# Pipelined attention, cross-attention and feed-forward layers over a batch of sequences

A Trainium2 kernel in raw Bass, and a series of changes to it. Each change is traced through the code, then its result is given.

The kernel splits 4 × 1024 rows into 16 chunks and runs them through a software pipeline: in pass n the engines work on chunk n in `pre`, head group n − 4 in the max stage, head group n − 5 in attention, chunk n − 9 in `mid`, n − 10 in `cross` and n − 11 in `last`. `walk` issues each pass as 32 slots on every engine, and `share` decides how many steps of the `last`, `cross` and pre/mid chains fall into each slot. PE does the matmuls and transposes, ACT the exponentials and copies out of PSUM, the DVE the maxima, normalisation and feed-forward products, Pool the biases, reciprocal roots and bf16 splits, and SP the loads and stores. Intermediate results travel through DRAM scratch tensors such as `q2_s`, `o1_s` and `o2_s`. Counting semaphores that start at `ON` and grow by a fixed amount per chunk or head group order the engines and the DMAs.

## The inputs

The reference program's inputs, by name, type and shape:

~~~text
x: float32 [4, 1024, 256]
ctx_1024: float32 [4, 154, 256]
L0_xattn_Wq1: float32 [256, 256]
L0_xattn_Wkv1: float32 [256, 512]
L0_xattn_Wo1: float32 [256, 256]
L0_xattn_bo1: float32 [256]
L0_xattn_Wq2: float32 [256, 256]
L0_xattn_Wkv2: float32 [256, 512]
L0_xattn_Wo2: float32 [256, 256]
L0_xattn_bo2: float32 [256]
L0_xattn_Wff1: float32 [256, 2048]
L0_xattn_bff1: float32 [2048]
L0_xattn_Wff2: float32 [1024, 256]
L0_xattn_bff2: float32 [256]
L0_xattn_ln1_s: float32 [256]
L0_xattn_ln1_b: float32 [256]
L0_xattn_ln2_s: float32 [256]
L0_xattn_ln2_b: float32 [256]
L0_xattn_ln3_s: float32 [256]
L0_xattn_ln3_b: float32 [256]
L1_xattn_Wq: float32 [256, 256]
L1_xattn_bq: float32 [256]
L1_xattn_Wk: float32 [256, 256]
L1_xattn_bk: float32 [256]
L1_xattn_Wv: float32 [256, 256]
L1_xattn_bv: float32 [256]
~~~

## The kernel

This version passes the check below. Parts that the changes do not touch are left out, as marked.

~~~python
from contextlib import ExitStack
import concourse.bass as bass
from concourse import mybir
F32 = mybir.dt.float32
BF16 = mybir.dt.bfloat16
ALU = mybir.AluOpType
ACT = mybir.ActivationFunctionType
AX_X = mybir.AxisListType.X
P = 128
B, S, D = 4, 1024, 256
H, DH = 16, 16
KD = D // P
CTX = 154
CT = CTX // 2
NCT = B * 2
CH = 256
TT = CH // P
NCH = B * S // CH
G = 4
W = P // G
NG = B * H // G
QH, QW = 2, 512
KT = S // P
STEPS = QH * KT
SLOTS = 2 * STEPS
NQ = S // P
PAIRS = G * NQ
FF = 4 * D
FM = FF // P
EPS = 1e-5
SCALE = 64 ** -0.5
GELU_A = 1.702
PART_AT = ((0, 1, 2), (2, 1, 0))
STACK = ((0, 1, 0), (1, 2, 2))
ROWS = 6 * DH
SHIFT = 2
MAX_LAG, ATT_LAG, MID_LAG, CROSS_LAG, LAST_LAG = 4, 5, 9, 10, 11
PRE_STEPS, MID_STEPS, CROSS_STEPS, LAST_STEPS = 8, 9, 36, 27
PRE_AT, CROSS_AT, LAST_AT = (1, 3, 20), (0, 0, 24), (1, 1, 32)
CROSS_LOAD, DEN_LOAD, DEN_INV, LAST_LOAD = 26, 25, 27, 29
SUB = 3
MAX_FROM, MAX_MID, MAX_END, MAX_TURN = 4, 14, 29, 29
MAX_EARLY = 21
def stages(n):
    return (n < NCH,) + tuple(0 <= n - lag < NCH for lag in (MAX_LAG, ATT_LAG, MID_LAG, CROSS_LAG, LAST_LAG))
ON = 1
SEGMENTS = [(0, 4), (4, 6), (6, 8), (8, 10), (10, 12), (12, 16), (16, 20), (20, 22), (22, 24), (24, 26), (26, 27)]
def share(total, slot, at):
    if slot < at[0] or total == 0:
        return 0
    return 1 + min(total - 1, max(0, -(-(total - 1) * (slot + 1 - at[1]) // (at[2] - at[1]))))
def max_tiles(at):
    place = at + 1 - SUB * MAX_FROM
    early, late = SUB * (MAX_MID - MAX_FROM), SUB * (MAX_END - MAX_MID)
    if place <= early:
        return max(0, -(-MAX_EARLY * place // early))
    return min(2 * PAIRS, MAX_EARLY - (MAX_EARLY - 2 * PAIRS) * (place - early) // late)
def xattn_kernel(nc, t, out):
    ctx = ExitStack()
    with ctx:
        def sb(name, shape, dt=F32):
            return ctx.enter_context(nc.sbuf_tensor(name, shape, dt))
        def ps(name, shape):
            return ctx.enter_context(nc.psum_tensor(name, shape, F32))
        def sem(name):
            return ctx.enter_context(nc.semaphore(name))
        parts_s = nc.dram_tensor("parts_s", (2, B * P * 3, KD, S), BF16).ap()
        v_s = nc.dram_tensor("v_s", (B * S, H * W), F32).ap()
        o1_s = nc.dram_tensor("o1_s", (B * H * W, S), F32).ap()
        q2_s = nc.dram_tensor("q2_s", (NCH * P * 3, KD, CH), BF16).ap()
        o2_s = nc.dram_tensor("o2_s", (NCH * H * W, CH), F32).ap()
        k2_s = nc.dram_tensor("k2_s", (P * 3, B, KD * CTX), BF16).ap()
        v2_s = nc.dram_tensor("v2_s", (B * CTX, H * W), F32).ap()
        kp_s = nc.dram_tensor("kp_s", (D, B * CTX), F32).ap()
        vp_s = nc.dram_tensor("vp_s", (B * CTX, D), F32).ap()
# ... lines 76 to 101 left out
        o_sb = sb("o_sb", [P, QH, QW])
        mxh = sb("mxh", [P, PAIRS, 2])
        mxq = sb("mxq", [P, PAIRS])
        sh_hi = sb("sh_hi", [PAIRS, P], BF16)
        sh_lo = sb("sh_lo", [PAIRS, P], BF16)
# ... lines 107 to 287 left out
        c_out = loop_sem("post_out")
        c_outst = loop_sem("post_out_stored")
        Q2F = 6
        def q2_heads(f):
            h0 = 3 * (f % Q2F)
            return f // Q2F, h0, min(3, H - h0)
        def within(v, hi):
            return v if isinstance(v, int) else nc.s_assert_within(
                v, 0, hi, skip_runtime_bounds_check_because="the loops' bounds are fixed by the shapes")
        def run(eng, body, segments):
            for n0, n1 in segments:
                if n1 - n0 <= 2:
                    for n in range(n0, n1):
                        body(n, n % 2, stages(n), stages(n - 1)[2], stages(n + 1))
                    continue
                with eng.Fori(n0 // 2, n1 // 2) as pair:
                    for u in range(2):
                        body(pair * 2 + u, u, stages(n0 + u), stages(n0 + u - 1)[2], stages(n0 + u + 1))
        def walk(n, flags, pre, mid, cross, last, att_work, max_work, tail, loads=lambda slot: None):
            has_pre, has_max, has_att, has_mid, has_cross, has_last = flags
            def pre_mid():
                work = mid(n - MID_LAG, has_pre) if has_mid else iter(())
                for _ in range(2 * has_mid):
                    next(work)
                    yield
                if has_pre:
                    yield from pre(n)
                yield from work
            chains = [
                (last(n - LAST_LAG) if has_last else iter(()), LAST_STEPS * has_last, LAST_AT),
                (cross(n - CROSS_LAG) if has_cross else iter(()), CROSS_STEPS * has_cross, CROSS_AT),
                (pre_mid(), PRE_STEPS * has_pre + MID_STEPS * has_mid, PRE_AT),
            ]
            def advance(i, slot):
                work, total, at = chains[i]
                for _ in range(share(total, slot - 1, at), share(total, slot, at)):
                    next(work)
            for slot in range(SLOTS):
                if has_max:
                    max_work(SUB * slot)
                if has_att:
                    att_work(slot)
                if has_max:
                    max_work(SUB * slot + 1)
                advance(0, slot)
                if has_max:
                    max_work(SUB * slot + 2)
                advance(1, slot)
                advance(2, slot)
                loads(slot)
            tail()
            assert all(next(work, None) is None for work, _, _ in chains)
        block = ctx.enter_context(nc.Block())
        @block.sync
        def _(sp):
            def wt(w):
                return w.rearrange("(k p) n -> p k n", p=P)
            def row(v):
                return v.partition_broadcast(P)
            def load_x(p):
                sp.dma_start(pre_x[:, :, :], t["x"].rearrange("b s d -> (b s) d").rearrange(
                    "(c i p) d -> c p i d", i=TT, p=P)[p]).then_inc(a_x, 16)
            for sem_ in loop_sems:
                sp.sem_inc(sem_, ON)
            load_x(0)
            at = 0
            for name in VECTORS:
                rows = t[name].shape[0] // P
                sp.dma_start(cols_n[at:at + rows, :], t[name].rearrange("(k p) -> k p", p=P)).then_inc(s_load, 16)
                at += rows
            for dst, name in ((wq1, "Wq1"), (wkv1, "Wkv1")):
                sp.dma_start(dst[:, :, :], wt(t["L0_xattn_" + name])).then_inc(s_load, 16)
            loads = [
                (ctx_n, t["ctx_1024"].rearrange("b (a p) d -> p (b a) d", p=CT)),
                (wkv2, wt(t["L0_xattn_Wkv2"])),
# ... lines 363 to 369 left out
            ]
            assert len(loads) == N_REST
            for dst, src in loads:
                sp.dma_start(dst, src).then_inc(s_load2, 16)
            def context():
                sp.wait_ge(s_k2hi, 4)
                sp.wait_ge(s_k2mid, 4)
                sp.wait_ge(s_k2lo, 4)
                for i in range(3):
                    sp.dma_start(k2_s.rearrange("(p t) b n -> t p (b n)", t=3)[PART_AT[1][i]],
                                 k2_part[i].rearrange("p b k n -> p (b k n)")).then_inc(s_store, 16)
                sp.wait_ge(s_kpb, 4)
                sp.dma_start(kp_s.rearrange("(k p) n -> p k n", p=P), kp_all[:, :, :]).then_inc(s_store, 16)
                sp.wait_ge(s_v2c, NCT)
                sp.dma_start(v2_s.rearrange("(c p) n -> p c n", p=CT), v2_all).then_inc(s_store, 16)
                sp.wait_ge(s_vpb, NCT)
                sp.dma_start(vp_s.rearrange("(c p) n -> p c n", p=CT), vp_all).then_inc(s_store, 16)
                sp.wait_ge(s_store, 6 * 16)
            def wait(of, count):
                sp.wait_ge(of, count)
                sp.sem_inc(p_sp, 1)
            def pre(p):
                for _ in range(4):
                    yield
# ... lines 394 to 406 left out
            def load_stacks(m, par):
                b, k, a = within(m // G, B - 1), (m % G) // 2, m % 2
                wait(a_qkst, ON + (b + 1) * (S // CH) * 32)
                wait(a_vst, ON + (b + 1) * (S // CH) * 16)
                later = not isinstance(m, int) or m >= 2
                if later:
                    wait(g_s, ON + (m - 1) * 64)
# ... lines 414 to 424 left out
            def packed(which, rows):
                return (rows.rearrange("(r w) (c s) -> r c w s", w=W, c=P // H)[:, :, DH, :],
                        den_c[which][:, :])
            def load_den(which, rows):
                dram, tile = packed(which, rows)
                sp.dma_start(tile, dram).then_inc(c_den[which], 16)
            def store_inv(which, rows):
                dram, tile = packed(which, rows)
                sp.dma_start(dram, tile).then_inc(c_inv[which], 16)
            def load_sums(dst, rows, done):
                for k in range(KD):
                    sp.dma_start(dst[:, k, :], rows.rearrange("(k h w) s -> k h w s", k=KD, w=W)[k, :, 0:DH, :]
                                 ).then_inc(done, 16)
            def load_inv(dst, rows, done):
                for k in range(KD):
                    sp.dma_start(dst[:, k, :], rows.rearrange("(k h w) s -> k h w s", k=KD, w=W)[
                        k, :, DH:DH + 1, :].to_broadcast([P // DH, DH, CH])).then_inc(done, 16)
            def mid(o, has_pre):
                b, c = within(o // (S // CH), B - 1), o % (S // CH)
                wait(c_q2, ON + o)
                wait(c_x[0], ON + o)
                sp.dma_start(x0[:, :, :], t["x"].rearrange("b s d -> (b s) d").rearrange(
                    "(c i p) d -> c p i d", i=TT, p=P)[o]).then_inc(c_x0, 16)
                for i in range(QH):
                    wait(g_ost[i], ON + (o // (S // CH) + 1) * (H // G) * 16)
                rows = o1_s.rearrange("(b r) (c s) -> b c r s", b=B, s=CH)[b, c]
                load_den(0, rows)
                load_sums(oT, rows, c_in)
                yield
                wait(c_rd[0], ON + o + 1)
                store_inv(0, rows)
                yield
                wait(c_inv[0], ON + (o + 1) * 16)
                load_inv(den, rows, c_in)
                for _ in range(MID_STEPS - 3):
                    yield
                wait(c_q2lo, ON + o + 1)
                sp.dma_start(q2_s.rearrange("(o p t) k s -> o p (t k s)", p=P, t=3)[o],
                             q2_parts[:, :, :].rearrange("p t n -> p (t n)")).then_inc(c_q2st, 16)
                yield
            def load_cross(o):
# ... lines 466 to 481 left out
                sp.dma_start(v2[:, :, :], v2_s.rearrange("(b a p) n -> b p a n", b=B, p=CT)[b]).then_inc(c_kv, 16)
            def cross(o):
                for _ in range(14):
                    yield
# ... lines 486 to 520 left out
            def last(o):
# ... lines 522 to 526 left out
                yield
            def body(n, u, flags, att_before, after):
                has_max, has_att = flags[1:3]
                grp, m = n - ATT_LAG, n - MAX_LAG
                def store_o(group, qh):
                    wait(g_o, ON + group * QH + qh + 1)
                    sp.dma_start(o1_s.rearrange("(m p) (q s) -> m q p s", p=P, q=QH)[group, qh],
                                 o_sb[:, qh, :]).then_inc(g_ost[qh], 16)
                if has_max:
                    load_stacks(m, u)
                if att_before:
                    store_o(grp - 1, 1)
                def max_work(at):
                    if at == SUB * MAX_TURN:
                        wait(g_slo, ON + m + 1)
                        for row_, part in ((ROWS, sh_hi), (ROWS + 1, sh_lo)):
                            sp.dma_start(qst[u][row_:row_ + 1, :, :].rearrange("a j (q p) -> a (j q) p", p=P),
                                         part[:, :]).then_inc(g_shl, 16)
                def att_work(slot):
                    if slot == SLOTS // 2 + 2:
                        store_o(grp, 0)
                def loads(slot):
                    if after[4] and slot == CROSS_LOAD:
                        load_cross(n + 1 - CROSS_LAG)
                    if after[5]:
                        for at, step in ((DEN_LOAD, load_last_den), (DEN_INV, store_last_inv),
                                         (LAST_LOAD, load_last), (SLOTS - 1, load_last_inv)):
                            if slot == at:
                                step(n + 1 - LAST_LAG)
                walk(n, flags, pre, mid, cross, last, att_work, max_work, lambda: None, loads)
# ... lines 557 to 561 left out
        def _(pool):
            nc.gpsimd.memset(ident[:, :], 0.0).then_inc(s_const, 1)
            pool.wait_ge(s_const, 1)
            nc.gpsimd.affine_select(out=ident[:, :], in_=ident[:, :], compare_op=ALU.not_equal, fill=1.0, base=0,
                                    pattern=[[-1, P]], channel_multiplier=1).then_inc(s_const, 1)
            nc.gpsimd.memset(neghalf[:, :], -0.5).then_inc(s_const, 1)
            v = v_sb[:, :, :, :]
            nc.gpsimd.memset(v, 0.0).then_inc(s_const, 1)
            pool.wait_ge(s_const, 4)
            nc.gpsimd.memset(v[:, :, :, DH:DH + 1], 1.0).then_inc(s_const, 1)
            def context():
                nc.gpsimd.memset(v2_all, 0.0).then_inc(s_zero, 1)
                pool.wait_ge(s_zero, 1)
                nc.gpsimd.memset(v2_all.rearrange("p c (h w) -> p (c h) w", w=W)[:, :, DH:DH + 1], 1.0).then_inc(s_zero, 1)
                pool.wait_ge(s_cols, 1)
                nc.gpsimd.tensor_scalar(b_tanh[:, :], bff1[:, FM:2 * FM], GELU_A / 2, 0.0, ALU.mult, ALU.add).then_inc(s_bias, 1)
                nc.gpsimd.tensor_scalar(b_half[:, :], bff1[:, FM:2 * FM], 0.5, 0.0, ALU.mult, ALU.add).then_inc(s_bias, 1)
                for f in range(4):
                    k, bs = f // 2, slice((f % 2) * B // 2, (f % 2 + 1) * B // 2)
                    pool.wait_ge(s_k2rest, f + 1)
                    nc.gpsimd.tensor_copy(k2_part[1][:, bs, k, :], k2_rest[:, f % 2, :, :]).then_inc(s_k2mid, 1)
                    pool.wait_ge(s_k2mid, f + 1)
                    nc.gpsimd.tensor_tensor(k2_part[2][:, bs, k, :], k2_rest[:, f % 2, :, :],
                                            k2_part[1][:, bs, k, :], ALU.subtract).then_inc(s_k2lo, 1)
            def rstd(mean_var, var_eps, rstd_, ready, eps_done, done, count):
                pool.wait_ge(ready, ON + count * 2)
                pool.sem_inc(p_pool, 1)
                nc.gpsimd.tensor_scalar(var_eps[:, :], mean_var[:, :, 1], EPS, 0.0, ALU.add, ALU.add).then_inc(eps_done, 1)
                pool.wait_ge(eps_done, ON + count)
                nc.gpsimd.tensor_tensor(rstd_[:, :], var_eps[:, :], neghalf[:, :], ALU.pow).then_inc(done, 1)
            def parts(x, part, at, copied, hi_ready, rest_ready, mid_ready, lo_ready, count):
                hi, mid, lo = [part[:, i, :] for i in at]
                pool.wait_ge(hi_ready, ON + count)
                pool.wait_ge(copied, ON + count)
                nc.gpsimd.tensor_tensor(x[:, :], x[:, :], hi, ALU.subtract).then_inc(rest_ready, 1)
                pool.wait_ge(rest_ready, ON + count)
                pool.sem_inc(p_pool, 1)
                nc.gpsimd.tensor_copy(mid, x[:, :]).then_inc(mid_ready, 1)
                pool.wait_ge(mid_ready, ON + count)
                nc.gpsimd.tensor_tensor(lo, x[:, :], mid, ALU.subtract).then_inc(lo_ready, 1)
            def pre(p):
                yield
                rstd(pre_mv, pre_ve, pre_rs, a_mv, a_ve, a_rs, p + 1)
                for _ in range(3):
                    yield
                pool.wait_ge(a_qkst, ON + p * 32)
                for i in range(2):
                    parts(qk_f[i], qk_parts[i], PART_AT[i], a_f[i], a_hi[i], a_rest[i], a_mid[i], a_lo[i], p + 1)
                    yield
                for _ in range(2):
                    yield
            def add_bias(dst, x, bias, done):
                for i in range(TT):
                    last = nc.gpsimd.tensor_tensor(dst[:, i, :], x[:, i, :], bias[:, :], ALU.add)
                last.then_inc(done, 1)
            def mid(o, has_pre):
                yield
                pool.wait_ge(c_x0, ON + (o + 1) * 16)
                add_bias(x0, x0, bo1, c_xb[0])
                for _ in range(3):
                    yield
                rstd(mv[0], ve[0], rs[0], c_mv[0], c_ve[0], c_rs[0], o + 1)
                for _ in range(3):
                    yield
                pool.wait_ge(c_q2st, ON + o * 16)
                parts(q2_f, q2_parts, PART_AT[0], c_q2f, c_q2hi, c_q2rest, c_q2mid, c_q2lo, o + 1)
                yield
                yield
            def cross(o):
                for _ in range(CROSS_STEPS):
                    yield
            def last_by(u):
                def last(o):
                    pool.wait_ge(c_outst, ON + o * 16)
                    add_bias(xb, x1[u], bo2, c_xb[1])
                    for _ in range(4):
                        yield
                    rstd(mv[1], ve[1], rs[1], c_mv[1], c_ve[1], c_rs[1], o + 1)
                    yield
                    pool.wait_ge(c_x[1], ON + o + 1)
                    add_bias(xb, x2, bff2, c_xb[2])
                    for _ in range(LAST_STEPS - 5):
                        yield
                return last
            def body(n, u, flags, att_before, after):
                walk(n, flags, pre, mid, cross, last_by(1 - u), lambda slot: None, lambda at: None, lambda: None)
            run(pool, body, SEGMENTS[:1])
            context()
            run(pool, body, SEGMENTS[1:])
        @block.scalar
        def _(act):
            act.wait_ge(s_colT, 1)
            nc.scalar.copy(cols[:, :], ps_o[:, 0:2 * FM + 8 * KD]).then_inc(s_cols, 1)
            act.wait_ge(s_cols, 1)
            act.wait_ge(s_const, 5)
            def context():
                for c in range(NCT):
                    act.wait_ge(s_ct, c + 1)
                    for k in range(KD):
                        copied = nc.scalar.copy(ctxT[k][:, c * CT:(c + 1) * CT], ps_w[c % 3][:, k * P:k * P + CT])
                    copied.then_inc(s_ctT, 1)
                for w in range(3):
                    act.wait_ge(s_wt, w + 1)
                    nc.scalar.copy(wlT[:, w, :, :].rearrange("p k n -> p (k n)"), ps_w[w][:, :]).then_inc(s_wlT, 1)
                half = B * CTX // 2
                for f in range(4):
                    k, span = f // 2, slice((f % 2) * half, (f % 2 + 1) * half)
                    bs = slice((f % 2) * B // 2, (f % 2 + 1) * B // 2)
                    act.wait_ge(s_k2, f + 1)
                    nc.scalar.copy(k2_part[0][:, bs, k, :], ps_s[f % 2][:, 0:half].rearrange("p (b n) -> p b n", n=CTX)
                                   ).then_inc(s_k2hi, 1)
                    act.wait_ge(s_kp, f + 1)
                    nc.scalar.activation(kp_all[:, k, span], ps_w[f % 2][:, 0:half], ACT.Identity,
                                         bias=bkl[:, k:k + 1]).then_inc(s_kpb, 1)
                act.wait_ge(s_zero, 2)
                for c in range(NCT):
                    act.wait_ge(s_v2, c + 1)
                    nc.scalar.copy(v2_all[:, c, :].rearrange("p (h w) -> p h w", w=W)[:, :, 0:DH],
                                   ps_w[c % 3][0:CT, 0:D].rearrange("p (h d) -> p h d", d=DH)).then_inc(s_v2c, 1)
                act.wait_ge(s_bias, 2)
            def affine(dst, src, layer, done):
                for k in range(KD):
                    nc.scalar.activation(dst[:, k, :], src[:, k * CH:(k + 1) * CH], ACT.Identity,
                                         scale=ln_s[:, layer, k:k + 1], bias=ln_b[:, layer, k:k + 1]).then_inc(done, 1)
            def pre(p):
                for _ in range(3):
                    yield
# ... lines 689 to 703 left out
                yield
            def mid(o, has_pre):
                for _ in range(6):
                    yield
                act.wait_ge(c_T[0], ON + o + 1)
                affine(oT, ps_pre, 1, c_y[0])
                yield
                act.wait_ge(c_q2, ON + o + 1)
                act.wait_ge(c_q2lo, ON + o)
                act.wait_ge(c_q2st, ON + o * 16)
                nc.scalar.copy(q2_parts[:, PART_AT[0][0], :], ps_pre[:, :]).then_inc(c_q2hi, 1)
                nc.scalar.copy(q2_f[:, :], ps_pre[:, :]).then_inc(c_q2f, 1)
                yield
                yield
            def cross_by(spare):
                def cross(o):
                    for _ in range(16):
                        yield
                    for h in range(H):
                        act.wait_ge(c_s, ON + o * H + h + 1)
                        act.wait_ge(c_av, ON + o * 4 + max(0, h // G - 1))
                        nc.scalar.activation(probs2[:, h % 8, :], cross_banks[spare][h % 2][0:CT, :], ACT.Exp,
                                             scale=SCALE).then_inc(c_e, 1)
# ... lines 727 to 735 left out
                return cross
            def last_by(spare):
                def last(o):
                    for _ in range(6):
                        yield
                    act.wait_ge(c_T[1], ON + o + 1)
                    affine(den2, ps_last, 2, c_y[1])
                    yield
                    for m in range(FM):
                        bank = last_banks[spare][m % 2]
                        act.wait_ge(c_f1, ON + o * FM + m + 1)
                        act.wait_ge(c_h, ON + o * FM + max(0, m - 1))
                        nc.scalar.activation(th[:, m % 2, :], bank[:, CH:2 * CH], ACT.Tanh, scale=GELU_A / 2,
                                             bias=b_tanh[:, m:m + 1]).then_inc(c_th, 1)
                        nc.scalar.activation(gb[:, m % 2, :], bank[:, CH:2 * CH], ACT.Identity, scale=0.5,
                                             bias=b_half[:, m:m + 1]).then_inc(c_gb, 1)
                        yield
                    for _ in range(5):
                        yield
                    act.wait_ge(c_T[2], ON + o + 1)
                    nc.scalar.copy(den2[:, :, :].rearrange("p k s -> p (k s)"), ps_last[:, :]).then_inc(c_y[2], 1)
                    yield
                    act.wait_ge(c_qp, ON + o + 1)
                    for k in range(KD):
                        nc.scalar.activation(oT2[:, k, :], ps_last[:, k * CH:(k + 1) * CH], ACT.Identity,
                                             bias=bql[:, k:k + 1]).then_inc(c_qpb, 1)
                    yield
                    yield
                    act.wait_ge(c_nm3, ON + o + 1)
                    for i in range(TT):
                        nc.scalar.activation(p3[:, i, :], ps_last[:, i * CH:i * CH + CTX], ACT.Exp,
                                             bias=nm3[:, i:i + 1], accum_out=sum3[:, i:i + 1]).then_inc(c_e3, 1)
                    yield
                    act.wait_ge(c_pT, ON + o + 1)
                    nc.scalar.copy(p3T[:, :, :].rearrange("p a s -> p (a s)"), ps_last[0:CT, :]).then_inc(c_pTc, 1)
                    yield
                    yield
                    yield
                return last
            def body(n, u, flags, att_before, after):
                grp = n - ATT_LAG
                def exp_tile(c, j):
                    act.wait_ge(g_s, ON + grp * 64 + c * G + j + 1)
                    act.wait_ge(g_av, ON + grp * STEPS + max(0, c - 1))
                    nc.scalar.activation(probs[:, c % 2, j, :], ps_s[j % 2][:, :], ACT.Exp, scale=SCALE).then_inc(g_e, 1)
                def o_copy(qh):
                    act.wait_ge(g_av, ON + grp * STEPS + (qh + 1) * KT)
                    act.wait_ge(g_ost[qh], ON + grp * 16)
                    nc.scalar.copy(o_sb[:, qh, :], ps_o[:, :]).then_inc(g_o, 1)
                def att_work(slot):
                    c, pair = divmod(slot, 2)
                    exp_tile(c, 2 * pair)
                    exp_tile(c, 2 * pair + 1)
                    if slot == SLOTS // 2:
                        o_copy(0)
                def tail():
                    if flags[2]:
                        o_copy(1)
                walk(n, flags, pre, mid, cross_by(not flags[2]), last_by(not flags[2]), att_work, lambda at: None, tail)
# ... lines 795 to 798 left out
        def _(dve):
            for tile in (kst[0], kst[1], k2st):
                nc.vector.memset(tile[ROWS:ROWS + SHIFT, :, :], 1.0).then_inc(s_ones, 1)
            def context():
                dve.wait_ge(s_load2, N_REST * 16)
                dve.wait_ge(s_cols, 1)
                half = B * CTX // 2
                for f in range(4):
                    k, bs = f // 2, slice((f % 2) * B // 2, (f % 2 + 1) * B // 2)
                    dve.wait_ge(s_k2hi, f + 1)
                    if f >= 2:
                        dve.wait_ge(s_k2lo, f - 1)
                    nc.vector.tensor_tensor(k2_rest[:, f % 2, :, :], ps_s[f % 2][:, 0:half].rearrange(
                        "p (b n) -> p b n", n=CTX), k2_part[0][:, bs, k, :], ALU.subtract).then_inc(s_k2rest, 1)
                for c in range(NCT):
                    dve.wait_ge(s_v2c, c + 1)
                    nc.vector.tensor_tensor(vp_all[:, c, :], ps_w[c % 3][0:CT, D:2 * D], bvl[0:CT, :],
                                            ALU.add).then_inc(s_vpb, 1)
# ... lines 817 to 823 left out
            def normalise(dst, x, mean_var, rstd_, done):
                for i in range(TT):
                    nc.vector.tensor_scalar(dst[:, i, :], x[:, i, :], mean_var[:, i, 0:1], rstd_[:, i:i + 1],
                                            ALU.subtract, ALU.mult).then_inc(done, 1)
            def pre(p):
                yield
                dve.wait_ge(a_x, ON + (p + 1) * 16)
# ... lines 831 to 836 left out
            def invert(which, o):
                dve.wait_ge(c_den[which], ON + (o + 1) * 16)
                nc.vector.reciprocal(den_c[which][:, :], den_c[which][:, :]).then_inc(c_rd[which], 1)
# ... lines 840 to 848 left out
            def mid_by(u, has_last):
                def mid(o, has_pre):
                    yield
                    invert(0, o)
                    yield
                    yield
                    dve.wait_ge(c_in, ON + (o + 1) * 64)
                    norm_o(0, oT, den)
                    yield
# ... lines 858 to 865 left out
                    for _ in range(4):
                        yield
                return mid
            def cross_by(spare):
                def cross(o):
                    yield
                    for f in range(2 * Q2F):
                        i, h0, nh = q2_heads(f)
                        dve.wait_ge(c_mt, ON + o * 2 * Q2F + f + 1)
                        nc.vector.tensor_reduce(mx2[:, h0:h0 + nh, i], cross_banks[spare][f % 2][:, 0:nh * CTX].rearrange(
                            "p (h n) -> p h n", h=nh), AX_X, ALU.max).then_inc(c_mx, 1)
                        yield
                    dve.wait_ge(c_mT, ON + o + 1)
                    negative(ps_cross[0:H * TT, 0:P], sh2_hi, sh2_lo, c_shi, c_slo, o + 1)
                    for _ in range(CROSS_STEPS - 13):
                        yield
                return cross
            def last_by(spare):
                def last(o):
                    for _ in range(3):
                        yield
                    dve.wait_ge(c_o2, ON + (o + 1) * 96)
                    norm_o(1, oT2, den2)
                    yield
                    dve.wait_ge(c_wo[1], ON + o + 1)
                    residual(1, x2, ps_last, xb, o)
                    stats(x2, st[1], mv[1], c_st[1], c_mv[1], o * 2)
                    yield
                    dve.wait_ge(c_rs[1], ON + o + 1)
                    normalise(oT2_rows, x2, mv[1], rs[1], c_xn[1])
                    yield
                    yield
                    for m in range(FM):
                        dve.wait_ge(c_th, ON + o * FM + m + 1)
                        dve.wait_ge(c_gb, ON + o * FM + m + 1)
                        nc.vector.scalar_tensor_tensor(th[:, m % 2, :], th[:, m % 2, :], 1.0, gb[:, m % 2, :],
                                                       ALU.add, ALU.mult).then_inc(c_gt, 1)
                        dve.wait_ge(c_gt, ON + o * FM + m + 1)
                        nc.vector.scalar_tensor_tensor(hT[:, m, :], last_banks[spare][m % 2][:, 0:CH], bff1[:, m:m + 1],
                                                       th[:, m % 2, :], ALU.add, ALU.mult).then_inc(c_h, 1)
                        yield
                    for _ in range(4):
# ... lines 908 to 914 left out
                    nc.vector.tensor_reduce(mx3[:, :], ps_last[:, :].rearrange("p (i n) -> p i n", i=TT)[:, :, 0:CTX],
                                            AX_X, ALU.max).then_inc(c_mx3, 1)
                    dve.wait_ge(c_mx3, ON + o + 1)
                    nc.vector.tensor_scalar(nm3[:, :], mx3[:, :], -1.0, None, ALU.mult).then_inc(c_nm3, 1)
                    yield
                    dve.wait_ge(c_e3, ON + (o + 1) * TT)
# ... lines 921 to 929 left out
                    yield
                return last
            def negative(src, hi, lo, hi_done, lo_done, count):
                nc.vector.tensor_scalar(hi[:, :], src, -1.0, None, ALU.mult).then_inc(hi_done, 1)
                dve.wait_ge(hi_done, ON + count)
                nc.vector.scalar_tensor_tensor(lo[:, :], src, -1.0, hi[:, :], ALU.mult, ALU.subtract).then_inc(lo_done, 1)
            def body(n, u, flags, att_before, after):
                m = n - MAX_LAG
                def max_work(at):
                    for i in range(max_tiles(at - 1), max_tiles(at)):
                        dve.wait_ge(g_mt, ON + m * 2 * PAIRS + i + 1)
                        nc.vector.tensor_reduce(mxh[:, i // 2, i % 2:i % 2 + 1], ps_max[i % 2][:, :], AX_X,
                                                ALU.max).then_inc(g_mx, 1)
                    if at == SUB * MAX_TURN - 1:
                        dve.wait_ge(g_mx, ON + (m + 1) * 2 * PAIRS)
                        nc.vector.tensor_reduce(mxq[:, :], mxh[:, :, :], AX_X, ALU.max).then_inc(g_mp, 1)
                    if at == SUB * MAX_TURN:
                        dve.wait_ge(g_mT, ON + m + 1)
                        dve.wait_ge(g_shl, ON + m * 32)
                        negative(ps_max[0][0:PAIRS, 0:P], sh_hi, sh_lo, g_shi, g_slo, m + 1)
                def inverses(slot):
                    if after[5] and slot == DEN_INV:
                        invert(1, n + 1 - LAST_LAG)
                walk(n, flags, pre, mid_by(1 - u, flags[5]), cross_by(not flags[2]), last_by(not flags[2]),
                     lambda slot: None, max_work, lambda: None, inverses)
            run(dve, body, SEGMENTS[:1])
            context()
            run(dve, body, SEGMENTS[1:])
        @block.tensor
        def _(pe):
            mm = nc.tensor.matmul
            pe.wait_ge(s_load, N_FIRST * 16)
            pe.wait_ge(s_const, 2)
            nc.tensor.transpose(ps_o[:, 0:2 * FM + 8 * KD], cols_n, ident[0:2 * FM + 8 * KD, 0:2 * FM + 8 * KD]
                                ).then_inc(s_colT, 1)
            pe.wait_ge(s_const, 5)
            def context():
                pe.wait_ge(s_load2, N_REST * 16)
                for c in range(NCT):
                    if c >= 3:
                        pe.wait_ge(s_ctT, c - 2)
                    for k in range(KD):
                        last = nc.tensor.transpose(ps_w[c % 3][:, k * P:k * P + CT], ctx_n[:, c, k * P:(k + 1) * P],
                                                   ident[0:CT, 0:CT])
                    last.then_inc(s_ct, 1)
                for w in range(3):
                    pe.wait_ge(s_ctT, NCT)
                    for kf in range(KD):
                        for kg in range(KD):
                            last = nc.tensor.transpose(ps_w[w][:, kf * D + kg * P:kf * D + (kg + 1) * P],
                                                       wl_n[w][:, kg, kf * P:(kf + 1) * P], ident[:, :])
                    last.then_inc(s_wt, 1)
                pe.wait_ge(s_wlT, 3)
                half = B * CTX // 2
                for f in range(4):
                    m, span = f // 2, slice((f % 2) * half, (f % 2 + 1) * half)
                    if f >= 2:
                        pe.wait_ge(s_k2rest, f - 1)
                    for k in range(KD):
                        last = mm(ps_s[f % 2][:, 0:half], wkv2[:, k, m * P:(m + 1) * P], ctxT[k][:, span],
                                  start=(k == 0), stop=(k == KD - 1))
                    last.then_inc(s_k2, 1)
                    if f >= 2:
                        pe.wait_ge(s_kpb, f - 1)
                    for k in range(KD):
                        last = mm(ps_w[f % 2][:, 0:half], wlT[:, 1, k, m * P:(m + 1) * P], ctxT[k][:, span],
                                  start=(k == 0), stop=(k == KD - 1))
                    last.then_inc(s_kp, 1)
                pe.wait_ge(s_kpb, 4)
                for c in range(NCT):
                    if c >= 3:
                        pe.wait_ge(s_vpb, c - 2)
                    for k in range(KD):
                        mm(ps_w[c % 3][0:CT, 0:D], ctxT[k][:, c * CT:(c + 1) * CT], wkv2[:, k, D:2 * D],
                           start=(k == 0), stop=(k == KD - 1))
                    for k in range(KD):
                        last = mm(ps_w[c % 3][0:CT, D:2 * D], ctxT[k][:, c * CT:(c + 1) * CT], wlT[:, 2, k, :],
                                  start=(k == 0), stop=(k == KD - 1))
                    last.then_inc(s_v2, 1)
                pe.wait_ge(s_vpb, NCT)
                pe.wait_ge(s_ones, 3)
# ... lines 1011 to 1028 left out
            def pre_by(has_mid):
                def pre(p):
                    for _ in range(3):
                        yield
# ... lines 1033 to 1048 left out
                return pre
            def mid(o, has_pre):
                for _ in range(3):
                    yield
# ... lines 1053 to 1067 left out
            def cross_by(spare):
                def cross(o):
                    yield
                    for f in range(2 * Q2F):
# ... lines 1072 to 1114 left out
                return cross
            def last_by(spare):
                def last(o):
                    for _ in range(3):
# ... lines 1119 to 1178 left out
                return last
            def body(n, u, flags, att_before, after):
                grp, m = n - ATT_LAG, n - MAX_LAG
                def max_work(at):
                    qs, ks = qst[u], kst[u]
                    for i in range(max_tiles(at - 1), max_tiles(at)):
                        j, q, k = i // 2 // NQ, i // 2 % NQ, i % 2
                        if i == 0:
                            pe.wait_ge(g_stack, ON + (m + 1) * 9 * 16)
                            pe.wait_ge(g_slo, ON + m)
                        pe.wait_ge(g_mx, ON + m * 2 * PAIRS + max(0, i - 1))
                        mm(ps_max[i % 2][:, :], qs[0:ROWS, j, q * P:(q + 1) * P],
                           ks[0:ROWS, j, k * 512:(k + 1) * 512], start=True, stop=True).then_inc(g_mt, 1)
                    if at == SUB * MAX_TURN:
                        pe.wait_ge(g_mp, ON + m + 1)
                        nc.tensor.transpose(ps_max[0][0:PAIRS, 0:P], mxq[:, :], ident[:, :]).then_inc(g_mT, 1)
                def scores(c, j):
                    qh, kt = divmod(c, KT)
                    if c == 0 and j == 0:
                        pe.wait_ge(g_shl, ON + (grp + 1) * 32)
                    pe.wait_ge(g_e, ON + grp * 64 + max(0, c * G + j - 1))
                    mm(ps_s[j % 2][:, :], kst[1 - u][:, j, kt * P:(kt + 1) * P],
                       qst[1 - u][:, j, qh * QW:(qh + 1) * QW], start=True, stop=True).then_inc(g_s, 1)
                def values(c):
                    qh, kt = divmod(c, KT)
                    pe.wait_ge(g_e, ON + grp * 64 + (c + 1) * G)
                    if kt == 0:
                        pe.wait_ge(g_o, ON + grp * QH + qh)
                    for j in range(G):
                        last = mm(ps_o[j * W:(j + 1) * W, :], vg[1 - u][:, kt, j * W:(j + 1) * W],
                                  probs[:, c % 2, j, :], start=(kt == 0), stop=(kt == KT - 1),
                                  tile_position=(0, j * W))
                    last.then_inc(g_av, 1)
                def att_work(slot):
                    c, pair = divmod(slot, 2)
                    scores(c, 2 * pair)
                    scores(c, 2 * pair + 1)
                    if pair == 0 and c > 0:
                        values(c - 1)
                def tail():
                    if flags[2]:
                        values(STEPS - 1)
                walk(n, flags, pre_by(flags[3]), mid, cross_by(not flags[2]), last_by(not flags[2]), att_work, max_work, tail)
# ... lines 1222 to 1224 left out
VECTORS = ["L0_xattn_bff1"] + [f"L0_xattn_ln{i + 1}_{c}" for c in "sb" for i in range(3)] + [
    "L1_xattn_bq", "L1_xattn_bk"]
N_FIRST = len(VECTORS) + 2
N_REST = 14
_INS = ["x", "ctx_1024"] + ["L0_xattn_" + s for s in (
# ... lines 1230 to 1232 left out
def kernel(**inputs):
# ... lines 1234 to 1239 left out
    for name in _INS:
        a = _np.ascontiguousarray(inputs[name])
        arrays[f"in_{name}_dram"] = a
        tensors[name] = nc.dram_tensor(f"in_{name}_dram", a.shape, _mybir.dt.from_np(a.dtype),
                                       kind="ExternalInput").ap()
    out = nc.dram_tensor("out_dram", (B, S, D), _mybir.dt.from_np(_np.dtype("float32")), kind="ExternalOutput").ap()
# ... lines 1246 to 1249 left out
~~~

## The check

Each version is built for the chip and then run in the instruction-level simulator with its race detector on. The run must end, and the outputs must be finite and agree with the reference within bounds. A version can fail by a data race (a PSUM bank conflict among them), a semaphore race, a deadlock, NaN or inf, wrong values, a read of memory that it has not written, or a refusal by the build. The simulator fills memory that was never written with NaN and refuses most reads of bytes that still belong to an earlier tile.

## Change 1, to the kernel above

~~~diff
--- before.py
+++ after.py
@@ -36,7 +36,7 @@
 SHIFT = 2
 MAX_LAG, ATT_LAG, MID_LAG, CROSS_LAG, LAST_LAG = 4, 5, 9, 10, 11
 PRE_STEPS, MID_STEPS, CROSS_STEPS, LAST_STEPS = 8, 9, 36, 27
-PRE_AT, CROSS_AT, LAST_AT = (1, 3, 20), (0, 0, 24), (1, 1, 32)
+PRE_AT, CROSS_AT, LAST_AT = (1, 5, 22), (0, 0, 24), (1, 1, 32)
 CROSS_LOAD, DEN_LOAD, DEN_INV, LAST_LOAD = 26, 25, 27, 29
 SUB = 3
 MAX_FROM, MAX_MID, MAX_END, MAX_TURN = 4, 14, 29, 29
@@ -303,7 +303,8 @@
                 with eng.Fori(n0 // 2, n1 // 2) as pair:
                     for u in range(2):
                         body(pair * 2 + u, u, stages(n0 + u), stages(n0 + u - 1)[2], stages(n0 + u + 1))
-        def walk(n, flags, pre, mid, cross, last, att_work, max_work, tail, loads=lambda slot: None):
+        def walk(n, flags, pre, mid, cross, last, att_work, max_work, tail, loads=lambda slot: None,
+                 late_last=False):
             has_pre, has_max, has_att, has_mid, has_cross, has_last = flags
             def pre_mid():
                 work = mid(n - MID_LAG, has_pre) if has_mid else iter(())
@@ -644,7 +645,8 @@
                         yield
                 return last
             def body(n, u, flags, att_before, after):
-                walk(n, flags, pre, mid, cross, last_by(1 - u), lambda slot: None, lambda at: None, lambda: None)
+                walk(n, flags, pre, mid, cross, last_by(1 - u), lambda slot: None, lambda at: None, lambda: None,
+                     late_last=True)
             run(pool, body, SEGMENTS[:1])
             context()
             run(pool, body, SEGMENTS[1:])
@@ -882,10 +884,11 @@
                 return cross
             def last_by(spare):
                 def last(o):
-                    for _ in range(3):
-                        yield
+                    yield
+                    yield
                     dve.wait_ge(c_o2, ON + (o + 1) * 96)
                     norm_o(1, oT2, den2)
+                    yield
                     yield
                     dve.wait_ge(c_wo[1], ON + o + 1)
                     residual(1, x2, ps_last, xb, o)
@@ -951,7 +954,7 @@
                     if after[5] and slot == DEN_INV:
                         invert(1, n + 1 - LAST_LAG)
                 walk(n, flags, pre, mid_by(1 - u, flags[5]), cross_by(not flags[2]), last_by(not flags[2]),
-                     lambda slot: None, max_work, lambda: None, inverses)
+                     lambda slot: None, max_work, lambda: None, inverses, late_last=True)
             run(dve, body, SEGMENTS[:1])
             context()
             run(dve, body, SEGMENTS[1:])
~~~

The change moves PRE_AT two slots later, gives walk a late_last parameter that its body does not read, and places the DVE's norm_o in last one step earlier. Two things are to be checked: whether c_o2 can reach ON + (o + 1) * 96 without work queued behind the DVE's earlier norm_o, and whether all pre and mid steps are issued within the slots under the new PRE_AT.

In pass n, `last` handles chunk o = n − 11. SP's `loads` calls `load_last_den`, `store_last_inv`, `load_last` and `load_last_inv` for `n + 1 - LAST_LAG` in slots 25, 27, 29 and 31, so the calls for o stand in SP's pass n − 1. The DVE's `invert(1, n + 1 - LAST_LAG)` stands in slot 27 of that pass too.

With `LAST_AT` = (1, 1, 32) and 27 steps, `share` gives 0, 2, 3 and 4 steps by slots 0 to 3, so `norm_o` moves from slot 3 to slot 2. Newly behind its wait are only cross steps 5 and 6, two reductions for chunk n − 10: `max_tiles` is 0 below `at` = 12, and pre_mid has no step in slots 2 to 4. That chunk's `last` comes a pass later, so the wait does not need them. The added `yield` keeps `c_wo[1]` in step 5.

The pre_mid chain has at most 8 + 9 = 17 steps. `share` gives 1 in slots 1 to 4, 2 in slot 5, and 1 + 16·17/17 = 17 by slot 21; totals of 8 or 9 are also complete by then. `SLOTS` is 32 and `CROSS_LOAD` is 26, so every step is issued in time.

Verdict: it passes the check.

Result: the version passed the check.

## Change 2, on top of change 1

This one passes the check and is taken as given; a later change starts from it.

~~~diff
--- before.py
+++ after.py
@@ -319,23 +319,26 @@
                 (cross(n - CROSS_LAG) if has_cross else iter(()), CROSS_STEPS * has_cross, CROSS_AT),
                 (pre_mid(), PRE_STEPS * has_pre + MID_STEPS * has_mid, PRE_AT),
             ]
-            def advance(i, slot):
+            def advance(i, slot, place=0, places=1):
                 work, total, at = chains[i]
-                for _ in range(share(total, slot - 1, at), share(total, slot, at)):
+                at = [x * places for x in at]
+                now = slot * places + place
+                for _ in range(share(total, now - 1, at), share(total, now, at)):
                     next(work)
             for slot in range(SLOTS):
-                if has_max:
-                    max_work(SUB * slot)
-                if has_att:
-                    att_work(slot)
-                if has_max:
-                    max_work(SUB * slot + 1)
-                advance(0, slot)
-                if has_max:
-                    max_work(SUB * slot + 2)
-                advance(1, slot)
-                advance(2, slot)
-                loads(slot)
+                for place in range(SUB):
+                    if has_max:
+                        max_work(SUB * slot + place)
+                    if place == 0 and has_att:
+                        att_work(slot)
+                    if place == 1 and not late_last:
+                        advance(0, slot)
+                    if place == 2:
+                        advance(2, slot)
+                        if late_last:
+                            advance(0, slot)
+                        loads(slot)
+                    advance(1, slot, place, SUB)
             tail()
             assert all(next(work, None) is None for work, _, _ in chains)
         block = ctx.enter_context(nc.Block())
~~~

## Change 3, on top of change 2

~~~diff
--- before.py
+++ after.py
@@ -648,8 +648,7 @@
                         yield
                 return last
             def body(n, u, flags, att_before, after):
-                walk(n, flags, pre, mid, cross, last_by(1 - u), lambda slot: None, lambda at: None, lambda: None,
-                     late_last=True)
+                walk(n, flags, pre, mid, cross, last_by(1 - u), lambda slot: None, lambda at: None, lambda: None)
             run(pool, body, SEGMENTS[:1])
             context()
             run(pool, body, SEGMENTS[1:])
~~~

The change drops late_last=True from Pool's walk, so Pool advances last before pre and mid in each slot while the DVE still advances it after. Two things are to be checked: whether add_bias rewrites xb only after the DVE's residual has read it, and whether the DVE can reach the stats that raise c_mv[1] without Pool work queued behind rstd's wait.

Pool's `last` writes `xb` twice. Step 1 waits for `c_outst` at `ON + o * 16` and does `add_bias(xb, x1[u], bo2, c_xb[1])`. Step 6 does `pool.wait_ge(c_x[1], ON + o + 1)` and then `add_bias(xb, x2, bff2, c_xb[2])`, which reads `x2`, the destination of the DVE's `residual(1, x2, ps_last, xb, o)`. The wait counts one per chunk and stands directly in front of the rewrite. Moving the chain within the slot carries both waits together with their writes, so `xb` stays protected.

`rstd` is step 5: Pool waits in slot 4, place 1, for `c_mv[1]`, and its pre and mid steps queue behind. The DVE's `stats` is also step 5, in slot 4, place 2. Under `PRE_AT` = (1, 5, 22), pre_mid issues one step in slot 1 and its second only in slot 5, for totals of 8, 9 or 17. Step 1 on the DVE is a bare `yield` in both `mid` and `pre`. Ahead of `stats` stand only cross reductions and three max tiles, waiting for PE through `c_mt` and `g_mt`, plus the `last` steps; the bias in `xb` was Pool's step 1. Pool's queued pre and mid work is not needed, so `c_mv[1]` arrives.

Verdict: it passes the check.

Result: the version passed the check.

## Change 4, to the kernel above

~~~diff
--- before.py
+++ after.py
@@ -36,11 +36,10 @@
 SHIFT = 2
 MAX_LAG, ATT_LAG, MID_LAG, CROSS_LAG, LAST_LAG = 4, 5, 9, 10, 11
 PRE_STEPS, MID_STEPS, CROSS_STEPS, LAST_STEPS = 8, 9, 36, 27
-PRE_AT, CROSS_AT, LAST_AT = (1, 3, 20), (0, 0, 24), (1, 1, 32)
+PRE_AT, CROSS_AT, LAST_AT = (1, 3, 24), (0, 0, 24), (1, 1, 32)
 CROSS_LOAD, DEN_LOAD, DEN_INV, LAST_LOAD = 26, 25, 27, 29
 SUB = 3
-MAX_FROM, MAX_MID, MAX_END, MAX_TURN = 4, 14, 29, 29
-MAX_EARLY = 21
+MAX_FROM, MAX_OVER, MAX_TURN = 4, 25, 29
 def stages(n):
     return (n < NCH,) + tuple(0 <= n - lag < NCH for lag in (MAX_LAG, ATT_LAG, MID_LAG, CROSS_LAG, LAST_LAG))
 ON = 1
@@ -50,11 +49,7 @@
         return 0
     return 1 + min(total - 1, max(0, -(-(total - 1) * (slot + 1 - at[1]) // (at[2] - at[1]))))
 def max_tiles(at):
-    place = at + 1 - SUB * MAX_FROM
-    early, late = SUB * (MAX_MID - MAX_FROM), SUB * (MAX_END - MAX_MID)
-    if place <= early:
-        return max(0, -(-MAX_EARLY * place // early))
-    return min(2 * PAIRS, MAX_EARLY - (MAX_EARLY - 2 * PAIRS) * (place - early) // late)
+    return min(2 * PAIRS, max(0, -(-2 * PAIRS * (at + 1 - SUB * MAX_FROM) // (SUB * MAX_OVER))))
 def xattn_kernel(nc, t, out):
     ctx = ExitStack()
     with ctx:
@@ -444,7 +439,7 @@
                 wait(c_q2, ON + o)
                 wait(c_x[0], ON + o)
                 sp.dma_start(x0[:, :, :], t["x"].rearrange("b s d -> (b s) d").rearrange(
-                    "(c i p) d -> c p i d", i=TT, p=P)[o]).then_inc(c_x0, 16)
+                    "(c i p) d -> c p i d", i=TT, p=P)[o]).then_inc(c_in, 16)
                 for i in range(QH):
                     wait(g_ost[i], ON + (o // (S // CH) + 1) * (H // G) * 16)
                 rows = o1_s.rearrange("(b r) (c s) -> b c r s", b=B, s=CH)[b, c]
~~~

The change spaces the max tiles evenly, stretches PRE_AT to slot 24, and makes the sync queue's x0 load increment c_in in place of c_x0. Two things are to be checked: whether the DVE's wait for c_in at ON + (o + 1) * 64 implies that oT and den have fully landed, and whether Pool's wait for c_x0 at ON + (o + 1) * 16 is met for every chunk.

Per chunk, SP's `load_sums(oT, rows, c_in)` issues `KD` = 2 DMAs of 16 and `load_inv(den, rows, c_in)` two more: the 64 that the DVE counts. The x0 load now adds 16, making 80. For o = 0 the value 65 can be met by x0, both sums and one `load_inv`, with half of `den` still in flight. This is a real fault, but that wait is `mid`'s step 4, behind three mid and eight pre steps: step 12 of pre_mid, slot 16 of pass 9.

Pool meets its own wait first. In pass 9, `mid(0)` waits in step 2, slot 3, for `c_x0` at `ON + (o + 1) * 16` = 17. The 16 per chunk came from the x0 load, which now raises `c_in`, so `c_x0` stays at 1 and Pool parks before `add_bias`.

Pool's queue is in order. Behind the wait stay the eight steps of `pre(9)`, with the `rstd` that raises `a_rs`, and `mid`'s `parts`, which raises `c_q2lo`. SP's last mid step needs `wait(c_q2lo, ON + o + 1)` = 2 while `c_q2lo` is 1. Pass 9 cannot end, and the kernel deadlocks.

Verdict: it deadlocks.

Result: the version deadlocked.

~~~text
DeadlockException: Deadlock detected!
simulate(): machine quiescent with 45 timeline(s) still parked — deadlock:
  core 0 I-14053: parked on DeviceAcquire { device: Engine { engine: PE, component: WAIT_STAGE }, role: OTHER, parts: DeviceParts { mask: 65535, mode: 0 } }
  core 0 I-14053: parked on SemWait { wait: SyncWait { sync_type: semaphore, id: 152, ant_name: Some("att_max"), wait_mode: sem_ge_imm, wait_value: Some(330), wait_reg: None }, receive_overhead_ns: 29 }
  core 0 I-14055: parked on DeviceAcquire { device: Engine { engine: PE, component: WAIT_STAGE }, role: OTHER, parts: DeviceParts { mask: 65535, mode: 0 } }
  core 0 I-14057: parked on DeviceAcquire { device: Engine { engine: PE, component: WAIT_STAGE }, role: OTHER, parts: DeviceParts { mask: 65535, mode: 0 } }
[cut]
~~~

## Change 5, to the kernel above

~~~diff
--- before.py
+++ after.py
@@ -36,11 +36,10 @@
 SHIFT = 2
 MAX_LAG, ATT_LAG, MID_LAG, CROSS_LAG, LAST_LAG = 4, 5, 9, 10, 11
 PRE_STEPS, MID_STEPS, CROSS_STEPS, LAST_STEPS = 8, 9, 36, 27
-PRE_AT, CROSS_AT, LAST_AT = (1, 3, 20), (0, 0, 24), (1, 1, 32)
+PRE_AT, CROSS_AT, LAST_AT = (1, 3, 24), (0, 0, 24), (1, 1, 32)
 CROSS_LOAD, DEN_LOAD, DEN_INV, LAST_LOAD = 26, 25, 27, 29
 SUB = 3
-MAX_FROM, MAX_MID, MAX_END, MAX_TURN = 4, 14, 29, 29
-MAX_EARLY = 21
+MAX_FROM, MAX_OVER, MAX_TURN = 4, 25, 29
 def stages(n):
     return (n < NCH,) + tuple(0 <= n - lag < NCH for lag in (MAX_LAG, ATT_LAG, MID_LAG, CROSS_LAG, LAST_LAG))
 ON = 1
@@ -50,11 +49,7 @@
         return 0
     return 1 + min(total - 1, max(0, -(-(total - 1) * (slot + 1 - at[1]) // (at[2] - at[1]))))
 def max_tiles(at):
-    place = at + 1 - SUB * MAX_FROM
-    early, late = SUB * (MAX_MID - MAX_FROM), SUB * (MAX_END - MAX_MID)
-    if place <= early:
-        return max(0, -(-MAX_EARLY * place // early))
-    return min(2 * PAIRS, MAX_EARLY - (MAX_EARLY - 2 * PAIRS) * (place - early) // late)
+    return min(2 * PAIRS, max(0, -(-2 * PAIRS * (at + 1 - SUB * MAX_FROM) // (SUB * MAX_OVER))))
 def xattn_kernel(nc, t, out):
     ctx = ExitStack()
     with ctx:
@@ -616,7 +611,7 @@
                 last.then_inc(done, 1)
             def mid(o, has_pre):
                 yield
-                pool.wait_ge(c_x0, ON + (o + 1) * 16)
+                pool.wait_ge(c_in, ON + (o + 1) * 80)
                 add_bias(x0, x0, bo1, c_xb[0])
                 for _ in range(3):
                     yield
~~~

The change spaces the max tiles evenly, stretches PRE_AT to slot 24, and makes Pool's mid wait for c_in at 80 per chunk in place of c_x0. Two things are to be checked: whether the increments of c_in reach ON + (o + 1) * 80 without work that depends on Pool passing this wait, and whether passing it implies that the x0 load has landed before add_bias.

`c_in` is raised by `load_sums(oT, rows, c_in)`, two DMAs of 16, and by `load_inv(den, rows, c_in)`, two more: 64 per chunk. The x0 load raises `c_x0` instead. In pass 9, Pool's `mid(0)` now waits for `c_in` at `ON + (o + 1) * 80` = 81. Chunk 0 can take `c_in` from 1 to 65 at most.

The missing 16 must come from `mid(1)`, which SP runs in pass 10. To get there SP has to finish `mid(0)`, whose last step holds `wait(c_q2lo, ON + o + 1)` = 2. `c_q2lo` leaves 1 through `parts(q2_f, q2_parts, ...)`, which stands in Pool's `mid(0)` behind the `c_in` wait. Pool waits for SP's chunk 1, and SP waits for Pool's chunk 0: the circle is closed and the kernel deadlocks.

`c_in` counts the `oT` and `den` loads, not the `x0` load. Pool never passes the wait, so the `add_bias` behind it is not reached.

Verdict: it deadlocks.

Result: the version deadlocked.

~~~text
DeadlockException: Deadlock detected!
simulate(): machine quiescent with 45 timeline(s) still parked — deadlock:
  core 0 I-14061: parked on DeviceAcquire { device: Engine { engine: PE, component: WAIT_STAGE }, role: OTHER, parts: DeviceParts { mask: 65535, mode: 0 } }
  core 0 I-14061: parked on SemWait { wait: SyncWait { sync_type: semaphore, id: 152, ant_name: Some("att_max"), wait_mode: sem_ge_imm, wait_value: Some(330), wait_reg: None }, receive_overhead_ns: 29 }
  core 0 I-14063: parked on DeviceAcquire { device: Engine { engine: PE, component: WAIT_STAGE }, role: OTHER, parts: DeviceParts { mask: 65535, mode: 0 } }
  core 0 I-14065: parked on DeviceAcquire { device: Engine { engine: PE, component: WAIT_STAGE }, role: OTHER, parts: DeviceParts { mask: 65535, mode: 0 } }
[cut]
~~~
